# A change to a kernel

A Trainium2 kernel in raw Bass. Each change is traced through the code before it is run; then its result is given, and at the end why.

## The inputs

From the reference program:

~~~python
kernel_name = 'mk_seq_preln_d2_jaxref_r8_64d589'
~~~

The reference program's inputs, by name, type and shape:

~~~text
L0_attn_x: float32 [4, 1024, 128]
L0_attn_q_heads: float32 [128, 128]
L0_attn_k_heads: float32 [128, 128]
L0_attn_v_heads: float32 [128, 128]
L0_attn_output_proj: float32 [128, 128]
L0_ffn_Wfc_s: float32 [128, 512]
L0_ffn_bfc_s: float32 [512]
L0_ffn_Wproj_s: float32 [512, 128]
L0_ffn_bproj_s: float32 [128]
L0_ffn_Wr: float32 [128, 8]
L0_ffn_Wfc: float32 [8, 128, 512]
L0_ffn_bfc: float32 [8, 512]
L0_ffn_Wproj: float32 [8, 512, 128]
L0_ffn_bproj: float32 [8, 128]
L1_attn_Wq: float32 [128, 16, 64]
L1_attn_Wkv_down: float32 [128, 32]
L1_attn_Wk_up: float32 [32, 16, 64]
L1_attn_Wv_up: float32 [32, 16, 64]
L1_attn_Wout: float32 [16, 64, 128]
L1_ffn_gate_w: float32 [16, 128]
L1_ffn_expert_bias: float32 [16]
L1_ffn_w_gate: float32 [16, 128, 128]
L1_ffn_w_up: float32 [16, 128, 128]
L1_ffn_w_down: float32 [16, 128, 128]
L1_ffn_shared_gate_w: float32 [128, 128]
L1_ffn_shared_up_w: float32 [128, 128]
L1_ffn_shared_down_w: float32 [128, 128]
~~~

## The kernel

This version passes the check below. Parts that the changes do not touch are left out, as marked.

~~~python
from contextlib import ExitStack
import concourse.bass as bass
from concourse import mybir
F32 = mybir.dt.float32
F32R = mybir.dt.float32r
BF16 = mybir.dt.bfloat16
ALU = mybir.AluOpType
ACT = mybir.ActivationFunctionType
AXX = mybir.AxisListType.X
P = 128
D = 128
BATCH, SEQ = 4, 1024
TOK = BATCH * SEQ
TILES = TOK // P
ST = 512
NST = TOK // ST
TPS = ST // P
TPB = SEQ // P
HEADS = 16
# ... lines 20 to 22 left out
def lin(g, a, c):
    u, par = g
    return u * (2 * a) + (par * a + c)
def rounds(eng, n):
    yield 0
    with eng.Fori(1, n) as u:
        yield u
def wait_past(eng, sem, value):
    if not isinstance(value, int) or value > 0:
        eng.wait_ge(sem, value)
class Shared:
    def __init__(self, nc, ctx):
        self.nc, self.ctx = nc, ctx
        sb = lambda n, s, d: ctx.enter_context(nc.sbuf_tensor(n, s, d))
        self.ident, self.ident_bf = sb("ident", [P, P], F32), sb("ident_bf", [P, P], BF16)
        self.mask_q, self.mask_k = sb("mask_q", [P, P], BF16), sb("mask_k", [P, P], BF16)
# ... lines 39 to 41 left out
    def sem(self, name):
        return self.ctx.enter_context(self.nc.semaphore(name))
def causal_pieces():
    full, partial = [], []
    for j in range(TPB):
        for half in range(SEQ // ST):
            q0, q1 = max(j * P, half * ST), (half + 1) * ST
            if q0 < q1:
                (full if q1 - q0 == ST else partial).append((j, q0, q1))
    pieces = [[seg] for seg in full]
    while partial:
        seg = partial.pop(0)
        mate = next(s for s in partial if s[2] - s[1] + seg[2] - seg[1] == ST)
        partial.remove(mate)
        pieces.append([seg, mate])
    return pieces
PIECES = causal_pieces()
NP = len(PIECES)
def ln_stats(k, name, load=None):
    nc, sem = k.nc, k.sem
    stats_done, combined, std_ready = sem(name + "_stats"), sem(name + "_comb"), sem(name + "_std")
    x_loaded = sem(name + "_xld")
    st = k.stats
    with nc.Block() as block:
# ... lines 66 to 70 left out
        def _(dve):
            if load is not None:
                dve.wait_ge(x_loaded, 16 * 2)
            with dve.Fori(0, TILES // 4) as u:
                for t in range(4):
                    last = nc.vector.bn_stats(st[:, bass.ds(u * 4 + t, 1), :].rearrange("p o s -> p (o s)"),
# ... lines 77 to 84 left out
            mean_e, m2_e, mean_o, m2_o = (st[:, :, i] for i in (1, 2, 4, 5))
            nc.vector.tensor_tensor(k.mean[:, :], mean_e, mean_o, ALU.add).then_inc(combined, 1)
            nc.vector.tensor_tensor(k.tmp[:, :], mean_e, mean_o, ALU.subtract).then_inc(combined, 1)
            nc.vector.tensor_tensor(k.rstd[:, :], m2_e, m2_o, ALU.add).then_inc(combined, 1)
# ... lines 89 to 93 left out
            link(nc.vector.scalar_tensor_tensor(k.rstd[:, :], k.tmp[:, :], D / 4.0, k.rstd[:, :], ALU.mult, ALU.add))
            link(nc.vector.tensor_scalar(k.rstd[:, :], k.rstd[:, :], 1.0 / D, EPS, ALU.mult, ALU.add))
            dve.wait_ge(std_ready, 1)
            link(nc.vector.reciprocal(k.rstd[:, :], k.rstd[:, :]))
# ... lines 98 to 104 left out
        last = nc_ts(k, xn[:, t, :], tile)
    last.then_inc(ready, 1)
def nc_ts(k, out, tile):
    one = bass.ds(tile, 1)
    return k.nc.vector.tensor_scalar(out, k.x[:, one, :].rearrange("p o d -> p (o d)"), k.mean[:, one], k.rstd[:, one],
                                     ALU.subtract, ALU.mult)
def project_0(k, w_q, w_k, w_v, scr_q, scr_k, scr_v):
    nc, sem = k.nc, k.sem
    VW = 9
    with ExitStack() as c:
        sb = lambda n, s, d: c.enter_context(nc.sbuf_tensor(n, s, d))
        pb = lambda n: c.enter_context(nc.psum_tensor(n, [P, ST], F32))
# ... lines 117 to 121 left out
        v1 = [sb(f"p0_v{i}", [P, TPS, HEADS, VW], F32) for i in range(2)]
# ... lines 123 to 125 left out
        loaded, ones, xn_ready, xT_done, xnT_ready = (sem("p0_" + n) for n in ("ld", "ones", "xn", "xT", "xnT"))
        q_done, k_done, v_done, hi_ready, lo_ready, v_ready = (sem("p0_" + n) for n in ("q", "k", "v", "hi", "lo", "vr"))
        stored = [sem(f"p0_st{i}") for i in range(2)]
        NSTORE = 8
        with nc.Block() as block:
            @block.sync
            def _(sp):
                for dst, src in ((wq, w_q), (wk, w_k), (wv, w_v)):
                    sp.dma_start(dst[:, :], src).then_inc(loaded, 16)
                for u in rounds(sp, NST // 2):
                    for par in range(2):
                        g = (u, par)
                        cols = slice(par * ST, (par + 1) * ST)
                        for n, scr in enumerate((scr_q, scr_k)):
# ... lines 140 to 169 left out
            def _(act):
                act.wait_ge(ones, 2)
                for u in rounds(act, NST // 2):
                    for par in range(2):
                        g = (u, par)
                        act.wait_ge(xT_done, lin(g, 1, 1))
                        nc.scalar.copy(xnT[par][:, :], xT_ps[par][:, :]).then_inc(xnT_ready, 1)
                        wait_past(act, stored[par], 16 * NSTORE * u)
                        for n, done in enumerate((q_done, k_done)):
                            act.wait_ge(done, lin(g, 1, 1))
                            nc.scalar.copy(hi[par][n][:, :], qk_ps[par][n][:, :]).then_inc(hi_ready, 1)
                        act.wait_ge(v_done, lin(g, 1, 1))
                        nc.scalar.copy(v1[par][:, :, :, 0:VW - 1],
                                       v_ps[par][:, :].rearrange("p (t h c) -> p t h c", t=TPS, h=HEADS)).then_inc(v_ready, 1)
            @block.tensor
            def _(pe):
                pe.wait_ge(loaded, 48)
                for u in rounds(pe, NST // 2):
                    for par in range(2):
                        g = (u, par)
                        pe.wait_ge(xn_ready, lin(g, 1, 1))
                        for t in range(TPS):
                            last = nc.tensor.transpose(xT_ps[par][:, t * P:(t + 1) * P], xn[par][:, t, :], k.ident[:, :])
                        last.then_inc(xT_done, 1)
                        pe.wait_ge(xnT_ready, lin(g, 1, 1))
                        wait_past(pe, lo_ready, 4 * u)
                        nc.tensor.matmul(qk_ps[par][0][:, :], wq[:, :], xnT[par][:, :], start=True, stop=True).then_inc(q_done, 1)
                        nc.tensor.matmul(qk_ps[par][1][:, :], wk[:, :], xnT[par][:, :], start=True, stop=True).then_inc(k_done, 1)
                        wait_past(pe, v_ready, 2 * u)
                        for t in range(TPS):
                            last = nc.tensor.matmul(v_ps[par][:, t * D:(t + 1) * D], xnT[par][:, t * P:(t + 1) * P], wv[:, :],
                                                    start=True, stop=True)
                        last.then_inc(v_done, 1)
def attention(k, name, HG, R, VD, scale, load_q, load_k, load_v, shared_k, out):
    nc, sem = k.nc, k.sem
    NG = BATCH * HEADS // HG
# ... lines 206 to 263 stand in the diff
            with eng.Fori(1, NG // 2 - 1) as u:
                step((u, 0))
# ... lines 266 to 275 stand in the diff
                def load_T(g):
# ... lines 277 to 353 stand in the diff
            @block.tensor
            def _(pe):
# ... lines 356 to 445 stand in the diff
    NC = NHG * GW // P
    with ExitStack() as c:
        sb = lambda n, s, d: c.enter_context(nc.sbuf_tensor(name + n, s, d))
        w = w_out
        stage = [sb(f"st{i}", [P, TPS, NHG * GW], F32) for i in range(2)]
        aT = [sb(f"aT{i}", [P, NC, ST], F32) for i in range(2)]
        aT_ps = [c.enter_context(nc.psum_tensor(name + f"aps{i}", [P, ST], F32)) for i in range(4)]
        y_ps = [c.enter_context(nc.psum_tensor(name + f"y{i}", [P, ST], F32)) for i in range(2)]
        staged, turned, aT_ready, y_ready, added = (sem(name + n) for n in ("sg", "tr", "aT", "y", "add"))
        with nc.Block() as block:
            @block.gpsimd
            def _(pool):
                for u in rounds(pool, NST // 2):
                    for par in range(2):
                        wait_past(pool, turned, u * (2 * NC))
                        for t in range(TPS):
                            last = nc.gpsimd.tensor_copy(
                                stage[par][:, t, :].rearrange("p (g c) -> p g c", g=NHG),
                                attn[:, bass.ds(u * NHG, NHG), par * TPS + t, :])
                            last.then_inc(staged, 1)
            @block.tensor
            def _(pe):
                for u in rounds(pe, NST // 2):
                    for par in range(2):
                        g = (u, par)
                        pe.wait_ge(staged, lin(g, TPS, TPS))
                        for n in range(NC):
# ... lines 473 to 477 left out
                            for t in range(TPS):
                                last = nc.tensor.transpose(aT_ps[m][:, t * P:(t + 1) * P], stage[par][:, t, n * P:(n + 1) * P],
                                                           k.ident[:, :])
# ... lines 481 to 489 left out
            def _(act):
                for u in rounds(act, NST // 2):
                    for par in range(2):
                        g = (u, par)
                        wait_past(act, y_ready, u * 2)
                        for n in range(NC):
                            act.wait_ge(turned, lin(g, NC, n + 1))
                            nc.scalar.copy(aT[par][:, n, :], aT_ps[(par * NC + n) % 4][:, :]).then_inc(aT_ready, 1)
            @block.vector
            def _(dve):
                for u in rounds(dve, NST // 2):
                    for par in range(2):
# ... lines 502 to 504 left out
                        nc.vector.tensor_tensor(rows, y_ps[par][:, :].rearrange("p (t d) -> p t d", t=TPS), rows,
                                                ALU.add).then_inc(added, 1)
def route(k, name, E, K, w_router, bias_row, xnT, gateT):
    nc, sem = k.nc, k.sem
    PAD = 6 if K == 2 else 0
    LOADED = 16 if bias_row is None else 32
    TAKEN, FILL = (-1.0, 3.0) if K == 2 else (-3e38, 0.0)
    with ExitStack() as c:
        sb = lambda n, s, d: c.enter_context(nc.sbuf_tensor(name + n, s, d))
        pb = lambda n: c.enter_context(nc.psum_tensor(name + n, [P, ST], F32))
        wr = sb("wr", [P, E], F32)
        bias = sb("bias", [P, E], F32)
        held = sb("held", [P, 1], F32)
# ... lines 518 to 531 left out
        loaded, filled, xn_ready, xT_done, xs_ready, x_kept = (sem(name + n) for n in ("ld", "fl", "xn", "xT", "xs", "xk"))
        l_done, lg_ready, pr_ready, chain, g_done, g_kept, gt_ready = (
            sem(name + n) for n in ("l", "lg", "pr", "ch", "gd", "gk", "gt"))
        with nc.Block() as block:
# ... lines 536 to 541 left out
            def _(pe):
                pe.wait_ge(loaded, LOADED)
                def gates(g):
                    pe.wait_ge(gt_ready, lin(g, 1, 1))
                    for t in range(TPS):
                        last = nc.tensor.transpose(g_ps[g[1]][0:2 * E, t * P:(t + 1) * P],
                                                   gt[g[1]][:, t, :, :].rearrange("p a e -> p (a e)"), k.ident[:, :])
                    last.then_inc(g_done, 1)
                for u in rounds(pe, NST // 2):
                    for par in range(2):
                        g = (u, par)
                        pe.wait_ge(xn_ready, lin(g, 1, 1))
                        for t in range(TPS):
                            last = nc.tensor.transpose(xT_ps[par][:, t * P:(t + 1) * P], xn[par][:, t, :], k.ident[:, :])
# ... lines 556 to 563 left out
            def _(act):
                for u in rounds(act, NST // 2):
                    for par in range(2):
# ... lines 567 to 569 left out
                        nc.scalar.copy(xs[par][:, :], xT_ps[par][:, :]).then_inc(xs_ready, 1)
# ... lines 571 to 576 left out
                        nc.scalar.copy(gateT[:, bass.ds(lin(g, ST, 0), ST)], g_ps[par][0:2 * E, :]).then_inc(g_kept, 1)
# ... lines 578 to 588 left out
            def _(dve):
# ... lines 590 to 593 left out
                def steps(u, par, per):
                    g = (u, par)
                    def link(ins):
                        count[0] += 1
                        ins.then_inc(chain, 1)
                        dve.wait_ge(chain, u * per + count[0])
                    def hold():
                        nc.vector.memset(held[:, :], 0.0)
                    normalise(k, dve, xn[par], g, xn_ready)
                    logits = l_ps[par][:, 0:TPS * E].rearrange("p (t e) -> p t e", t=TPS)
                    wide = lambda a: a.unsqueeze(2).broadcast_to([P, TPS, E])
# ... lines 605 to 607 left out
                    if K == 2:
                        link(nc.vector.tensor_reduce(s, logits, AXX, ALU.max))
# ... lines 610 to 612 left out
                        for t in range(TPS):
                            n = nc.vector.max(srt[par][:, t, :], pr[par][:, t, 0:E])
                            n.then_inc(chain, 1)
                        count[0] += TPS
                        dve.wait_ge(chain, u * per + count[0])
                        link(nc.vector.tensor_copy(top[par][:, :, 0:K], srt[par][:, :, 0:K]))
                        values, chosen = pr[par], p
                    else:
                        nc.vector.tensor_copy(lg[par][:, :, :], logits).then_inc(lg_ready, 1)
                        dve.wait_ge(pr_ready, lin(g, 1, 1))
                        link(nc.vector.tensor_scalar(p, p, 1.0, None, ALU.add))
                        link(nc.vector.reciprocal(p, p))
                        link(nc.vector.tensor_tensor(sel[par][:, :, :], p, bias[:, :].unsqueeze(1).broadcast_to([P, TPS, E]), ALU.add))
                        hold()
                        for t in range(TPS):
                            nc.vector.max(top[par][:, t, :], sel[par][:, t, :]).then_inc(chain, 1)
                        count[0] += TPS
                        dve.wait_ge(chain, u * per + count[0])
                        values, chosen = sel[par], sel[par][:, :, :]
                    hold()
                    for t in range(TPS):
                        nc.vector.match_replace(rep[par][:, t, :], top[par][:, t, :], values[:, t, :], TAKEN).then_inc(chain, 1)
                    count[0] += TPS
                    dve.wait_ge(chain, u * per + count[0])
# ... lines 637 to 639 left out
                    link(nc.vector.tensor_reduce(s, r, AXX, ALU.add))
                    link(nc.vector.reciprocal(s, s))
# ... lines 642 to 654 left out
def moe_0(k, w_fc, b_fc, w_proj, b_proj, b_proj_s, xnT, gateT, sel):
    nc, sem = k.nc, k.sem
    E, NCH = 8, 4
    NE = E + 1
    NH = NE * NCH
    with ExitStack() as c:
        sb = lambda n, s, d: c.enter_context(nc.sbuf_tensor("m0_" + n, s, d))
        pb = lambda n: c.enter_context(nc.psum_tensor("m0_" + n, [P, ST], F32))
# ... lines 663 to 672 left out
        b_ps, t_ps = pb("b"), pb("t")
        loaded, split, fc_done, h_ready, y_done = (sem("m0_" + n) for n in ("ld", "sp", "fc", "h", "y"))
        gb_done, gb_ready, summed, turned, added = (sem("m0_" + n) for n in ("gd", "gb", "sum", "tr", "add"))
        NDVE = 1 + 2 * E
        with nc.Block() as block:
# ... lines 678 to 685 left out
            def _(pe):
                pe.wait_ge(loaded, 16 * (4 + 2 * NE))
                pe.wait_ge(split, 2)
                def supertile(g, u, par):
# ... lines 690 to 717 left out
                    for t in range(TPS):
                        last = nc.tensor.transpose(t_ps[:, t * P:(t + 1) * P], acc[par][:, t * P:(t + 1) * P], k.ident[:, :])
# ... lines 720 to 724 left out
            def _(act):
                act.wait_ge(loaded, 16 * (4 + 2 * NE))
                for u in rounds(act, NST // 2):
                    for par in range(2):
                        g = (u, par)
                        for n in range(NH):
# ... lines 731 to 734 left out
                            if ch == 0 and e:
                                wait_past(act, gb_done, lin(g, E, e))
                                wait_past(act, summed, lin(g, NDVE, 2 * (e - 2) if e >= 3 else 0))
                                nc.scalar.copy(gb[e % 2][:, :], b_ps[:, :]).then_inc(gb_ready, 1)
            @block.vector
            def _(dve):
# ... lines 741 to 744 left out
                def supertile(g, par):
                    n = 0
                    def step():
                        nonlocal n
                        n += 1
                        return lin(g, NDVE, n)
                    dve.wait_ge(y_done, lin(g, NE, 1))
                    wait_past(dve, turned, g[0] * 2)
                    nc.vector.tensor_scalar(acc[par][:, :], y_ps[0][:, :], bps[:, 0:1], None, ALU.add)\
# ... lines 754 to 756 left out
                    for e in range(1, NE):
# ... lines 758 to 760 left out
                        dve.wait_ge(summed, step())
                        nc.vector.tensor_tensor(acc[par][:, :], acc[par][:, :], prod[e % 2][:, :], ALU.add).then_inc(summed, 1)
                        dve.wait_ge(summed, step())
                    dve.wait_ge(turned, lin(g, 1, 1))
                    rows = k.x[:, bass.ds(lin(g, TPS, 0), TPS), :]
                    nc.vector.tensor_tensor(rows, t_ps[:, :].rearrange("p (t d) -> p t d", t=TPS), rows, ALU.add)\
# ... lines 767 to 770 left out
def absorb(k, w_qT, w_kT, w_vT, w_out, a_q, a_v):
    nc, sem = k.nc, k.sem
    HD, LD = 64, 32
    HPC = P // LD
    with ExitStack() as c:
        sb = lambda n, s: c.enter_context(nc.sbuf_tensor("ab_" + n, s, F32))
# ... lines 777 to 780 left out
        loaded, q_done, v_done, kept = (sem("ab_" + n) for n in ("ld", "q", "v", "kept"))
# ... lines 782 to 803 left out
def project_1(k, a_q, w_kv, scr_q, scr_k, scr_v):
    nc, sem = k.nc, k.sem
    LD = 32
    NC = HEADS * LD // P
    NT = NC + 1
    with ExitStack() as c:
        sb = lambda n, s, d: c.enter_context(nc.sbuf_tensor("p1_" + n, s, d))
        pb = lambda n: c.enter_context(nc.psum_tensor("p1_" + n, [P, ST], F32))
# ... lines 812 to 818 left out
        t_ps = [pb(f"t{i}") for i in range(NT)]
        v_ps = pb("v")
        loaded, ones, xn_ready, xT_done, xnT_ready, t_done, v_done, hi_ready, lo_ready, v_ready = (
            sem("p1_" + n) for n in ("ld", "ones", "xn", "xT", "xnT", "t", "v", "hi", "lo", "vr"))
        stored = [sem(f"p1_st{i}") for i in range(2)]
        NSTORE = 2 * NT + 1
        rows = [P] * NC + [LD]
        with nc.Block() as block:
# ... lines 827 to 849 left out
            def _(dve):
                for u in rounds(dve, NST // 2):
                    for par in range(2):
# ... lines 853 to 856 left out
                        for n in range(NT):
                            dve.wait_ge(hi_ready, lin(g, NT, n + 1))
                            nc.vector.tensor_tensor(lo[par][0:rows[n], n, :], t_ps[n][0:rows[n], :],
                                                    hi[par][0:rows[n], n, :].bitcast(F32), ALU.subtract).then_inc(lo_ready, 1)
            @block.scalar
            def _(act):
                act.wait_ge(ones, 2)
                for u in rounds(act, NST // 2):
                    for par in range(2):
                        g = (u, par)
                        act.wait_ge(xT_done, lin(g, 1, 1))
                        nc.scalar.copy(xnT[par][:, :], xT_ps[par][:, :]).then_inc(xnT_ready, 1)
                        wait_past(act, stored[par], u * (16 * NSTORE))
                        for n in range(NT):
                            act.wait_ge(t_done, lin(g, NT, n + 1))
                            nc.scalar.copy(hi[par][0:rows[n], n, :], t_ps[n][0:rows[n], :]).then_inc(hi_ready, 1)
                        act.wait_ge(v_done, lin(g, 1, 1))
                        nc.scalar.copy(v1[par][:, :, 0:LD], v_ps[:, 0:TPS * LD].rearrange("p (t c) -> p t c", t=TPS))\
                            .then_inc(v_ready, 1)
            @block.tensor
            def _(pe):
                pe.wait_ge(loaded, 16)
                for u in rounds(pe, NST // 2):
                    for par in range(2):
                        g = (u, par)
                        pe.wait_ge(xn_ready, lin(g, 1, 1))
                        for t in range(TPS):
                            last = nc.tensor.transpose(xT_ps[par][:, t * P:(t + 1) * P], xn[par][:, t, :], k.ident[:, :])
                        last.then_inc(xT_done, 1)
                        pe.wait_ge(xnT_ready, lin(g, 1, 1))
                        for n in range(NT):
                            wait_past(pe, lo_ready, lin(g, NT, 0) if n == NT - 1 else lin(g, NT, 0))
                            w = a_q[:, n * P:(n + 1) * P] if n < NC else wkv[:, :]
                            nc.tensor.matmul(t_ps[n][0:rows[n], :], w, xnT[par][:, :], start=True, stop=True).then_inc(t_done, 1)
# ... lines 891 to 895 left out
def moe_1(k, w_g, w_u, w_d, xnT, gateT, sel, out):
    nc, sem = k.nc, k.sem
    E = 16
    NE = E + 1
    with ExitStack() as c:
        sb = lambda n, s, d: c.enter_context(nc.sbuf_tensor("m1_" + n, s, d))
        pb = lambda n: c.enter_context(nc.psum_tensor("m1_" + n, [P, ST], F32))
# ... lines 903 to 910 left out
        b_ps, y_ps, t_ps = pb("b"), pb("y"), pb("t")
        loaded, g_done, u_done, gb_done, gb_ready, silu_ready, prod_ready, h_ready = (
            sem("m1_" + n) for n in ("ld", "g", "u", "gd", "gb", "si", "pr", "h"))
        y_done, y_kept, turned, added, stored = (sem("m1_" + n) for n in ("yd", "yk", "tr", "add", "st"))
        with nc.Block() as block:
            @block.sync
            def _(sp):
# ... lines 918 to 920 left out
                with sp.Fori(0, NST) as s:
# ... lines 922 to 926 left out
            def _(pe):
                pe.wait_ge(loaded, 48)
                def supertile(g, par):
# ... lines 930 to 951 left out
                    for t in range(TPS):
                        last = nc.tensor.transpose(t_ps[:, t * P:(t + 1) * P], y[par][:, t * P:(t + 1) * P], k.ident[:, :])
# ... lines 954 to 958 left out
            def _(act):
                for u in rounds(act, NST // 2):
                    for par in range(2):
                        g = (u, par)
                        for e in range(NE):
# ... lines 964 to 966 left out
                            if e < E:
                                act.wait_ge(gb_done, lin(g, E, e + 1))
                                wait_past(act, h_ready, lin(g, NE, max(e - 1, 0)))
                                nc.scalar.copy(gb[e % 2][:, :], b_ps[:, :]).then_inc(gb_ready, 1)
                        act.wait_ge(y_done, lin(g, 1, 1))
                        wait_past(act, turned, u * 2)
                        nc.scalar.copy(y[par][:, :], y_ps[:, :]).then_inc(y_kept, 1)
            @block.vector
            def _(dve):
                for u in rounds(dve, NST // 2):
                    for par in range(2):
# ... lines 978 to 994 left out
                        nc.vector.tensor_tensor(rows, t_ps[:, :].rearrange("p (t d) -> p t d", t=TPS), rows, ALU.add)\
                            .then_inc(added, 1)
def constants(k, sel0, sel1):
    nc, sem = k.nc, k.sem
    made, cast = sem("c_made"), sem("c_cast")
    with ExitStack() as c:
        raw = [c.enter_context(nc.sbuf_tensor(f"c_sel{n}", [s.shape[0], s.shape[1], P], F32)) for n, s in enumerate((sel0, sel1))]
        with nc.Block() as block:
            @block.gpsimd
            def _(pool):
# ... lines 1005 to 1011 left out
                for t in (k.ident, k.ident_bf):
                    nc.gpsimd.affine_select(out=t[:, :], in_=t[:, :], compare_op=ALU.not_equal, fill=1.0, base=0,
                                            pattern=[[-1, P]], channel_multiplier=1).then_inc(made, 1)
                nc.gpsimd.affine_select(out=k.mask_q[:, :], in_=k.mask_q[:, :], compare_op=ALU.is_ge, fill=MASKED, base=0,
                                        pattern=[[-1, P]], channel_multiplier=1).then_inc(made, 1)
                nc.gpsimd.affine_select(out=k.mask_k[:, :], in_=k.mask_k[:, :], compare_op=ALU.is_ge, fill=MASKED, base=0,
                                        pattern=[[1, P]], channel_multiplier=-1).then_inc(made, 1)
                n += 4
                for t in raw:
                    E = t.shape[1]
                    for part in range(2):
                        pool.wait_ge(made, n)
                        nc.gpsimd.affine_select(out=t[:, :, :], in_=t[:, :, :], compare_op=ALU.not_equal, fill=1.0, base=-part * E,
                                                pattern=[[-1, E], [0, P]], channel_multiplier=1).then_inc(made, 1)
# ... lines 1026 to 1031 left out
def transformer(nc, a, out):
    scr = lambda n, s: nc.dram_tensor(n, s, F32, kind="Internal").ap()
    q0, k0 = (scr(n, [2, BATCH, P, SEQ]) for n in ("scr_q0", "scr_k0"))
    v0 = scr("scr_v0", [BATCH, 4, P, TPB, 36])
    q1, k1 = scr("scr_q1", [2, BATCH, 512, SEQ]), scr("scr_k1", [2, BATCH, 32, SEQ])
    v1 = scr("scr_v1", [BATCH, P, TPB, 33])
    def split_rows(scr, HG, R, parts):
        def load(sp, tile, g, s):
            for n, part in enumerate(parts):
                src = scr[part].rearrange("b c n -> (b c) n")[bass.ds(lin(g, HG * R, 0), HG * R), :]
                sp.dma_start(tile[n * R:(n + 1) * R, :, :].bitcast(F32), src.rearrange("(h r) n -> r h n", h=HG)).then_inc(s, 16)
# ... lines 1043 to 1062 left out
        sb = lambda c, n, s, d=F32: c.enter_context(nc.sbuf_tensor(n, s, d))
# ... lines 1064 to 1094 left out
def load_weights(k, name, dst, src):
    loaded = k.sem(name)
# ... lines 1097 to 1130 left out
~~~

## The check

Each version is built for the chip and then run in the instruction-level simulator with its race detector on. The run must end, and the outputs must be finite and agree with the reference within bounds. A version can fail by a data race, a semaphore race, a deadlock, NaN or inf, wrong values, a read of memory that it has not written, or a refusal by the build. The simulator fills memory that was never written with NaN and refuses most reads of bytes that still belong to an earlier tile.

## Change 1, to the kernel above

~~~diff
--- before.py
+++ after.py
@@ -206,58 +206,73 @@
     CT = P // HG
     VW = VD + 1
     MROW = 96
-    KROWS = MROW
     KH = 1 if shared_k else HG
+    KI = (lambda h: 0) if shared_k else (lambda h: h)
     NSLOT = NP * HG
     NLOAD = 6
-    per_head = [[("S", h, i) for i in reversed(range(TPB))] for h in range(HG)]
-    base_units = []
+    LEAD = 6
+    DIAGONALS = [[(off, seg) for off, seg in zip((0, p[0][2] - p[0][1]), p) if seg[1] == seg[0] * P] for p in PIECES]
+    NDIAG = [sum(map(len, DIAGONALS[:p + 1])) for p in range(NP)]
+    PER_MASK = NDIAG[-1]
+    chain = []
     for h in range(HG):
-        base_units += per_head[h][:1]
-        if h:
-            base_units.append(("m", h - 1, 0))
-        base_units += per_head[h][1:]
-    base_units.append(("m", HG - 1, 0))
-    with_out = base_units[:4] + [("o", 0, 0)] + base_units[4:]
+        blocks = [("S", h, i) for i in reversed(range(TPB))]
+        chain += blocks[:1] + ([("m", h - 1, 0)] if h else []) + blocks[1:]
+    chain.append(("m", HG - 1, 0))
+    S_ORDER = {u: n for n, u in enumerate(x for x in chain if x[0] == "S")}
+    NU = len(chain)
+    start_units = [(*x, 0) for x in chain] + [(*x, 1) for x in chain[:LEAD]]
+    own = [(*x, 1) for x in chain[LEAD:]]
+    base_units = own + [(*x, 2) for x in chain[:LEAD]]
+    OUT_AT = 4
+    with_out = base_units[:OUT_AT] + [("o", 0, 0, -1)] + base_units[OUT_AT:]
     with ExitStack() as c:
         sb = lambda n, s, d: c.enter_context(nc.sbuf_tensor(name + n, s, d))
         qS = [sb(f"qS{i}", [P, HG, SEQ], F32R) for i in range(2)]
         kS = [sb(f"kS{i}", [P, KH, SEQ], F32R) for i in range(2)]
         qT = [sb(f"qT{i}", [P, HG, SEQ], F32R) for i in range(2)]
         kT = [sb(f"kT{i}", [P, KH, SEQ], F32R) for i in range(2)]
-        vst = [sb(f"v{i}", [P, TPB, HG if not shared_k else 1, VW], F32) for i in range(2)]
+        vst = [sb(f"v{i}", [P, TPB, KH, VW], F32) for i in range(2)]
         prob = [sb(f"p{i}", [P, HG, ST], F32) for i in range(2)]
         mneg = [sb(f"m{i}", [P, HG, TPB], F32) for i in range(2)]
+        mrow = [sb(f"mr{i}", [TPB, HG, P], F32R) for i in range(2)]
         osb = [sb(f"o{i}", [P, SEQ], F32) for i in range(2)]
         rec = [sb(f"rec{i}", [P, TPB, HG], F32) for i in range(2)]
         zero = sb("zero", [P, ST], BF16)
-        one = sb("one", [1, SEQ], F32)
+        bound = sb("bound", [P, P], F32)
+        one = osb[0]
         s_ps = [c.enter_context(nc.psum_tensor(name + f"S{i}", [P, SEQ], F32)) for i in range(2)]
         t_ps = [c.enter_context(nc.psum_tensor(name + f"T{i}", [P, ST], F32)) for i in range(2)]
         o_ps = c.enter_context(nc.psum_tensor(name + "O", [P, SEQ], F32))
-        init, one_set, zeroed, unit_ready, red_done, mcopy_done, out_done = (
-            sem(name + n) for n in ("init", "one", "zd", "unit", "red", "mc", "out"))
-        st_ready, exp_done, pv_done, o_copied, rec_done = (sem(name + n) for n in ("st", "exp", "pv", "oc", "rec"))
+        init, one_set, unit_ready, red_done, mcopy_done, out_done = (
+            sem(name + n) for n in ("init", "one", "unit", "red", "mc", "out"))
+        st_ready, exp_done, masked, pv_done, o_copied, rec_done = (
+            sem(name + n) for n in ("st", "exp", "mask", "pv", "oc", "rec"))
+        bounded = sem(name + "bound")
         ldS = [sem(name + f"ldS{i}") for i in range(2)]
         ldT = [sem(name + f"ldT{i}") for i in range(2)]
-        def unit_base(g):
-            if isinstance(g[0], int) and lin(g, 1, 0) == 0:
-                return NP * HG
-            return lin(g, NP * HG + 1, NP * HG - 1)
-        def unit_slot(g):
-            n = g[1] if isinstance(g[0], int) and lin(g, 1, 0) == 0 else g[1] + 1
-            return n % 2
+        row_set = [[sem(name + f"row{i}{h}") for h in range(HG)] for i in range(2)]
         def after(g, n):
             u, par = g
             return (u + (par + n) // 2, (par + n) % 2)
-        def first(g):
-            return isinstance(g[0], int) and lin(g, 1, 0) == 0
-        def final(g):
-            return isinstance(g[0], int) and lin(g, 1, 0) == NG - 1
+        def at(g, step):
+            return isinstance(g[0], int) and lin(g, 1, 0) == step
+        def unit_base(g):
+            return NU + LEAD if at(g, 0) else lin(g, NU + 1, NU + LEAD - 1)
+        def unit_slot(g):
+            return (LEAD + (g[1] if at(g, 0) else g[1] + 1)) % 2
         def units_of(g):
-            if final(g):
-                return [("o", 0, 0)]
-            return base_units if first(g) else with_out
+            if at(g, NG - 1):
+                return [("o", 0, 0, -1)]
+            if at(g, NG - 2):
+                return own[:OUT_AT] + [("o", 0, 0, -1)] + own[OUT_AT:]
+            return base_units if at(g, 0) else with_out
+        def before(g):
+            units = start_units if at(g, 0) else own if at(g, NG - 1) else base_units
+            shift = 0 if at(g, 0) else -1
+            return [(x[0], x[1], x[2], x[3] + shift) for x in units[-2:]]
+        def beside(units, slot):
+            return range(min(slot, len(units)), min(slot + 1, len(units)) if slot < NSLOT - 1 else len(units))
         def main_steps(eng, step):
             step((0, 0))
             step((0, 1))
@@ -266,10 +281,11 @@
                 step((u, 1))
             step((NG // 2 - 1, 0))
             step((NG // 2 - 1, 1))
+        END = (NG // 2 - 1, 1)
         with nc.Block() as block:
             @block.sync
             def _(sp):
-                sp.wait_ge(init, 8)
+                sp.wait_ge(init, 2 * 4)
                 def load_S(g):
                     load_q(sp, qS[g[1]], g, ldS[g[1]])
                     load_k(sp, kS[g[1]], g, ldS[g[1]])
@@ -277,77 +293,102 @@
                     load_q(sp, qT[g[1]], g, ldT[g[1]])
                     load_k(sp, kT[g[1]], g, ldT[g[1]])
                     load_v(sp, vst[g[1]], g, ldT[g[1]])
+                def set_row(g, h):
+                    sp.wait_ge(mcopy_done, lin(g, HG, h + 1))
+                    sp.dma_start(qT[g[1]][MROW:MROW + 1, h, :].bitcast(F32),
+                                 mrow[g[1]][:, h, :].bitcast(F32)).then_inc(row_set[g[1]][h], 16)
+                def step(g):
+                    if not at(g, 0) and not at(g, NG - 1):
+                        sp.wait_ge(pv_done, lin(g, NP, 0))
+                        load_T(after(g, 1))
+                    if not at(g, NG - 2) and not at(g, NG - 1):
+                        sp.wait_ge(red_done, lin(g, TPB * HG, TPB * HG))
+                        load_S(after(g, 2))
+                    if not at(g, NG - 1):
+                        for h in range(HG):
+                            set_row(after(g, 1), h)
                 load_S((0, 0))
+                load_S((0, 1))
                 load_T((0, 0))
-                load_S((0, 1))
                 load_T((0, 1))
-                def next_loads(g):
-                    sp.wait_ge(red_done, lin(g, TPB * HG, TPB * HG))
-                    load_S(after(g, 2))
-                    sp.wait_ge(pv_done, lin(g, NP, NP))
-                    load_T(after(g, 2))
-                with sp.Fori(0, NG // 2 - 1) as u:
-                    next_loads((u, 0))
-                    next_loads((u, 1))
+                for h in range(HG):
+                    set_row((0, 0), h)
+                main_steps(sp, step)
             @block.gpsimd
             def _(pool):
                 for t in (*qS, *kS, *qT, *kT):
                     nc.gpsimd.memset(t[:, :, :].bitcast(F32), 0.0).then_inc(init, 1)
+                nc.gpsimd.memset(bound[:, :], 3e38).then_inc(bounded, 1)
+                pool.wait_ge(bounded, 1)
+                nc.gpsimd.affine_select(out=bound[:, :], in_=bound[:, :], compare_op=ALU.is_ge, fill=0.0, base=0,
+                                        pattern=[[1, P]], channel_multiplier=-1).then_inc(bounded, 1)
+                pool.wait_ge(bounded, 2)
+                def step(g):
+                    for p in range(NP):
+                        if not DIAGONALS[p]:
+                            continue
+                        pool.wait_ge(exp_done, lin(g, NSLOT, (p + 1) * HG))
+                        for off, _ in DIAGONALS[p]:
+                            block_ = prob[(g[1] + p) % 2][:, :, off:off + P]
+                            nc.gpsimd.tensor_tensor(block_, block_, bound[:, :].unsqueeze(1).broadcast_to([P, HG, P]), ALU.min)\
+                                .then_inc(masked, 1)
+                main_steps(pool, step)
             @block.vector
             def _(dve):
-                nc.vector.memset(one[:, :], 1.0).then_inc(one_set, 1)
+                nc.vector.memset(one[0:1, :], 1.0).then_inc(one_set, 1)
                 nc.vector.memset(zero[:, :], 0.0).then_inc(one_set, 1)
                 dve.wait_ge(one_set, 2)
-                dve.wait_ge(init, 8)
+                dve.wait_ge(init, 2 * 4)
                 for t in kT:
                     for h in range(KH):
                         nc.vector.tensor_copy(t[MROW:MROW + 1, h, :], one[0:1, :]).then_inc(one_set, 1)
-                def consume(units, base, slot, gS, gO):
-                    n_red = 0
-                    for n, (kind, h, i) in enumerate(units):
+                def consume(units, base, slot, g):
+                    for n, (kind, h, i, ahead) in enumerate(units):
                         if kind == "m":
                             continue
+                        _, par = after(g, ahead)
                         dve.wait_ge(unit_ready, base + (n + 1))
                         buf = s_ps[(slot + n) % 2]
                         if kind == "S":
-                            nc.vector.tensor_reduce(mneg[gS[1]][:, h, i:i + 1], buf[:, 0:(i + 1) * P], AXX, ALU.max,
+                            nc.vector.tensor_reduce(mneg[par][:, h, i:i + 1], buf[:, 0:(i + 1) * P], AXX, ALU.max,
                                                     negate=True).then_inc(red_done, 1)
                         else:
+                            gO = after(g, ahead)
                             o = buf[:, :].rearrange("p (i h c) -> p i h c", i=TPB, h=HG)
-                            nc.vector.reciprocal(rec[gO[1]][:, :, :], o[:, :, :, VD]).then_inc(rec_done, 1)
+                            nc.vector.reciprocal(rec[par][:, :, :], o[:, :, :, VD]).then_inc(rec_done, 1)
                             dve.wait_ge(rec_done, lin(gO, 1, 1))
                             nc.vector.tensor_tensor(
                                 out[:, bass.ds(lin(gO, 1, 0), 1), :, :].rearrange("p o i (h c) -> p (o i) h c", h=HG),
-                                o[:, :, :, 0:VD], rec[gO[1]][:, :, :].unsqueeze(3).broadcast_to([P, TPB, HG, VD]),
+                                o[:, :, :, 0:VD], rec[par][:, :, :].unsqueeze(3).broadcast_to([P, TPB, HG, VD]),
                                 ALU.mult).then_inc(out_done, 1)
-                consume(base_units, 0, 0, (0, 0), None)
-                def step(g):
-                    consume(units_of(g), unit_base(g), unit_slot(g), after(g, 1), after(g, -1) if not first(g) else None)
-                main_steps(dve, step)
-                consume([("o", 0, 0)], unit_base((NG // 2 - 1, 1)) + 1, unit_slot((NG // 2 - 1, 1)) + 1, None, (NG // 2 - 1, 1))
+                consume(start_units, 0, 0, (0, 0))
+                main_steps(dve, lambda g: consume(units_of(g), unit_base(g), unit_slot(g), g))
+                consume([("o", 0, 0, 0)], unit_base(END) + 1, unit_slot(END) + 1, END)
             @block.scalar
             def _(act):
-                def copy_max(base, slot, n, h, gS):
+                def copy_max(base, slot, n, g, h):
                     act.wait_ge(unit_ready, base + (n + 1))
-                    nc.scalar.copy(qT[gS[1]][MROW:MROW + 1, h, :], s_ps[(slot + n) % 2][0:1, :]).then_inc(mcopy_done, 1)
-                act.wait_ge(init, 8)
-                for n, (kind, h, i) in enumerate(base_units):
+                    nc.scalar.copy(mrow[g[1]][:, h, :], s_ps[(slot + n) % 2][0:TPB, 0:P]).then_inc(mcopy_done, 1)
+                for n, (kind, h, _, ahead) in enumerate(start_units):
                     if kind == "m":
-                        copy_max(0, 0, n, h, (0, 0))
+                        copy_max(0, 0, n, (0, 0), h)
                 def step(g):
                     units = units_of(g)
                     for p in range(NP):
                         for h in range(HG):
                             slot = p * HG + h
                             act.wait_ge(st_ready, lin(g, NSLOT, slot + 1))
-                            if h == 0 and not (first(g) and p < 2):
+                            if h == 0 and not (at(g, 0) and p < 2):
                                 act.wait_ge(pv_done, lin(g, NP, p - 1))
                             nc.scalar.activation(prob[(g[1] + p) % 2][:, h, :], t_ps[slot % 2][:, :], ACT.Exp, scale=scale)\
                                 .then_inc(exp_done, 1)
-                            todo = units[slot:slot + 1] if slot < NSLOT - 1 else units[slot:]
-                            for n, (kind, hm, _) in enumerate(todo):
+                            for n in beside(units, slot):
+                                kind, hm, _, ahead = units[n]
                                 if kind == "m":
-                                    copy_max(unit_base(g), unit_slot(g), slot + n, hm, after(g, 1))
+                                    gm = after(g, ahead)
+                                    if not at(gm, 1):
+                                        act.wait_ge(row_set[gm[1]][hm], gm[0] * 16)
+                                    copy_max(unit_base(g), unit_slot(g), n, gm, hm)
                     act.wait_ge(pv_done, lin(g, NP, NP))
                     nc.scalar.copy(osb[g[1]][:, :], o_ps[:, :]).then_inc(o_copied, 1)
                 main_steps(act, step)
@@ -356,90 +397,81 @@
                 pe.wait_ge(one_set, 2 + 2 * KH)
                 for b in range(SEQ // ST):
                     nc.tensor.matmul(o_ps[:, b * ST:(b + 1) * ST], zero[:, 0:P], zero[:, :], start=True, stop=True)
-                def unit(units, base, slot, n, gS, gO, before):
-                    kind, h, i = units[n]
-                    prev = units[n - 2] if n >= 2 else before[n] if before else None
+                def unit(units, last_units, base, slot, n, g):
+                    kind, h, i, ahead = units[n]
+                    gU = after(g, ahead)
+                    prev = units[n - 2] if n >= 2 else last_units[n] if last_units else None
                     if prev is not None:
-                        back = 0 if n >= 2 else 1
+                        gP = after(g, prev[3])
                         if prev[0] == "S":
-                            order = [x for x in base_units if x[0] == "S"].index(prev)
-                            pe.wait_ge(red_done, lin(gS, TPB * HG, order + 1 - back * TPB * HG))
+                            pe.wait_ge(red_done, lin(gP, TPB * HG, S_ORDER[prev[:3]] + 1))
                         elif prev[0] == "m":
-                            pe.wait_ge(mcopy_done, lin(gS, HG, prev[1] + 1 - back * HG))
+                            pe.wait_ge(mcopy_done, lin(gP, HG, prev[1] + 1))
                         else:
-                            pe.wait_ge(out_done, lin(gO, 1, 1))
+                            pe.wait_ge(out_done, lin(gP, 1, 1))
                     buf = s_ps[(slot + n) % 2]
                     if kind == "S":
-                        if n == 0:
-                            pe.wait_ge(ldS[gS[1]], 16 * NLOAD + gS[0] * (16 * NLOAD))
+                        if (h, i) == (0, TPB - 1):
+                            pe.wait_ge(ldS[gU[1]], gU[0] * (16 * NLOAD) + 16 * NLOAD)
                         w = (i + 1) * P
-                        q = qS[gS[1]][0:KROWS, h, i * P:(i + 1) * P]
+                        q = qS[gU[1]][0:MROW, h, i * P:(i + 1) * P]
                         for c0 in range(0, w, ST):
                             c1 = min(c0 + ST, w)
-                            nc.tensor.matmul(buf[:, c0:c1], q, kS[gS[1]][0:KROWS, 0 if shared_k else h, c0:c1],
-                                             start=True, stop=c1 < w)
+                            nc.tensor.matmul(buf[:, c0:c1], q, kS[gU[1]][0:MROW, KI(h), c0:c1], start=True, stop=c1 < w)
                         last = nc.tensor.matmul(buf[:, i * P:w], k.ident_bf[:, :], k.mask_q[:, :], start=False, stop=True)
                     elif kind == "m":
-                        done = [x for x in base_units if x[0] == "S"].index(("S", h, 0)) + 1
-                        pe.wait_ge(red_done, lin(gS, TPB * HG, done))
+                        pe.wait_ge(red_done, lin(gU, TPB * HG, S_ORDER[("S", h, 0)] + 1))
+                        last = nc.tensor.transpose(buf[0:TPB, 0:P], mneg[gU[1]][:, h, :], k.ident[:, :])
+                    else:
+                        pe.wait_ge(o_copied, lin(gU, 1, 1))
                         for b in range(TPB):
-                            last = nc.tensor.transpose(buf[0:1, b * P:(b + 1) * P], mneg[gS[1]][:, h, b:b + 1], k.ident[:, :])
-                    else:
-                        pe.wait_ge(o_copied, lin(gO, 1, 1))
-                        for b in range(TPB):
-                            last = nc.tensor.transpose(buf[:, b * P:(b + 1) * P], osb[gO[1]][:, b * P:(b + 1) * P], k.ident[:, :])
+                            last = nc.tensor.transpose(buf[:, b * P:(b + 1) * P], osb[gU[1]][:, b * P:(b + 1) * P], k.ident[:, :])
                     last.then_inc(unit_ready, 1)
-                for n in range(len(base_units)):
-                    unit(base_units, 0, 0, n, (0, 0), None, None)
+                for n in range(len(start_units)):
+                    unit(start_units, None, 0, 0, n, (0, 0))
                 order = [seg for piece in PIECES for seg in piece]
                 opens = {b: next(s for s in order if s[1] // ST == b) for b in range(SEQ // ST)}
                 closes = {b: [s for s in order if s[1] // ST == b][-1] for b in range(SEQ // ST)}
                 def values(g, p):
-                    pe.wait_ge(exp_done, lin(g, NSLOT, (p + 1) * HG))
-                    if p == 0 and not first(g):
-                        wait_past(pe, o_copied, lin(g, 1, 0))
+                    if DIAGONALS[p]:
+                        pe.wait_ge(masked, lin(g, PER_MASK, NDIAG[p]))
+                    else:
+                        pe.wait_ge(exp_done, lin(g, NSLOT, (p + 1) * HG))
+                    if p == 0 and not at(g, 0):
+                        pe.wait_ge(o_copied, lin(g, 1, 0))
                     off = 0
                     for seg in PIECES[p]:
                         j, q0, q1 = seg
                         for h in range(HG):
-                            last = nc.tensor.matmul(
-                                o_ps[h * CT:h * CT + VW, q0:q1], vst[g[1]][:, j, 0 if shared_k else h, :],
-                                prob[(g[1] + p) % 2][:, h, off:off + q1 - q0],
-                                start=opens[q0 // ST] == seg, stop=closes[q0 // ST] == seg)
+                            last = nc.tensor.matmul(o_ps[h * CT:h * CT + VW, q0:q1], vst[g[1]][:, j, KI(h), :],
+                                                    prob[(g[1] + p) % 2][:, h, off:off + q1 - q0],
+                                                    start=opens[q0 // ST] == seg, stop=closes[q0 // ST] == seg)
                         off += q1 - q0
                     last.then_inc(pv_done, 1)
                 def step(g):
                     units = units_of(g)
-                    gS, gO = after(g, 1), after(g, -1) if not first(g) else None
-                    pe.wait_ge(ldT[g[1]], 16 * (NLOAD + 1) + g[0] * (16 * (NLOAD + 1)))
+                    pe.wait_ge(ldT[g[1]], g[0] * (16 * (NLOAD + 1)) + 16 * (NLOAD + 1))
                     for p in range(NP):
                         for h in range(HG):
                             slot = p * HG + h
                             if p == 0:
-                                pe.wait_ge(mcopy_done, lin(g, HG, h + 1))
-                            if not (first(g) and slot < 2):
+                                pe.wait_ge(row_set[g[1]][h], g[0] * 16 + 16)
+                            if not (at(g, 0) and slot < 2):
                                 pe.wait_ge(exp_done, lin(g, NSLOT, slot - 1))
-                            buf, off = t_ps[slot % 2], 0
+                            off = 0
                             for j, q0, q1 in PIECES[p]:
-                                diagonal = q0 == j * P
-                                last = nc.tensor.matmul(buf[:, off:off + q1 - q0],
-                                                        kT[g[1]][0:MROW + 1, 0 if shared_k else h, j * P:(j + 1) * P],
-                                                        qT[g[1]][0:MROW + 1, h, q0:q1], start=True, stop=not diagonal)
-                                if diagonal:
-                                    last = nc.tensor.matmul(buf[:, off:off + P], k.ident_bf[:, :], k.mask_k[:, :],
-                                                            start=False, stop=True)
+                                last = nc.tensor.matmul(t_ps[slot % 2][:, off:off + q1 - q0],
+                                                        kT[g[1]][0:MROW + 1, KI(h), j * P:(j + 1) * P],
+                                                        qT[g[1]][0:MROW + 1, h, q0:q1], start=True, stop=True)
                                 off += q1 - q0
                             last.then_inc(st_ready, 1)
-                            todo = range(slot, slot + 1) if slot < NSLOT - 1 else range(slot, len(units))
-                            for n in todo:
-                                if n < len(units):
-                                    unit(units, unit_base(g), unit_slot(g), n, gS, gO, base_units[-2:])
+                            for n in beside(units, slot):
+                                unit(units, before(g), unit_base(g), unit_slot(g), n, g)
                         if p:
                             values(g, p - 1)
                     values(g, NP - 1)
                 main_steps(pe, step)
-                g = (NG // 2 - 1, 1)
-                unit([("m", 0, 0), ("m", 0, 0), ("o", 0, 0)][2:], 0, unit_slot(g) + 1, 0, None, g, None)
+                unit([("o", 0, 0, 0)], None, 0, unit_slot(END) + 1, 0, END)
 def project_out(k, name, attn, w_out, NHG):
     nc, sem = k.nc, k.sem
     GW = attn.shape[3]
~~~

### Trace

1. Hunks in order.
   - Constants: `LEAD = 6`, `DIAGONALS`, `NDIAG`, `chain`, and four-part units with an `ahead` offset.
   - Buffers: `mrow`, `bound`, `one = osb[0]`. Semaphores `masked`, `bounded`, `row_set` are added; `zeroed` is removed.
   - Counting helpers: `at`, `unit_base`, `unit_slot`, `units_of`, `before`, `beside`.
   - SP: `set_row` DMAs the max row into `qT` row 96, and the loads are reordered.
   - Pool: `bound` is built, then diagonal blocks of `prob` are clamped with `min`.
   - DVE: `consume` takes its group from `ahead`.
   - ACT: `copy_max` writes `mrow`.
   - PE: `unit` uses `S_ORDER`, one `[8, 128]` transpose per `m`, no `mask_k` matmul, and waits on `masked` and `row_set`.

2. Pieces. TPB = 8 and ST = 512 give six full segments: (0,0,512), (0,512,1024), (1,..), (2,..), (3,..), (4,512,1024). The partial pairs are (1,3), (2,6), (5,7). So NP = 9. Diagonals sit in pieces 0, 5, 6, 7, 8 with counts 1, 1, 2, 2, 2. `NDIAG` = 1,1,1,1,1,2,4,6,8 and `PER_MASK` = 8. The offset of a second segment is the first one's length, which matches `off += q1 - q0`.

3. Does the clamp mask correctly? `bound` keeps 3e38 where q - k >= 0 and is filled with 0 elsewhere, so `min` zeroes exactly k > q, even if the exp there overflowed. Pool touches only SBUF here. Pool waits `exp_done` for the whole piece and PE waits `masked` at `lin(g, 8, NDIAG[p])`, the full count for that piece. ACT rewrites the same `prob` two pieces later, after `pv_done` at `lin(g, NP, p - 1)`, and that PV matmul had waited for `masked`. The two `bound` instructions are separated by `pool.wait_ge(bounded, 1)`. Closed.

4. `one = osb[0]`: DVE copies row 0 into `kT` and increments `one_set`. PE waits `one_set >= 2 + 2 * KH` before any matmul, and ACT's first write of `osb[0]` follows `pv_done`. Closed.

5. Row 96 of `qT`. `set_row(after(g, 1), h)` follows `sp.wait_ge(pv_done, lin(g, NP, 0))`, so group g-1, the previous user of that buffer, is finished. In step 0 the target is fresh, after `init` 8. PE waits `row_set` at `g[0] * 16 + 16`, one DMA per group, head and parity. ACT reuses `mrow` only after `row_set >= gm[0] * 16`, that is, after all earlier DMAs from that buffer. `osb`, `mrow` and `bound` change the space by little: 4 KiB of `one` goes, and with HG = 4 (suggested by `scr_v0`'s width 36 = 4 * 9) `mrow` adds 4 KiB and `bound` 512 bytes.

6. Loads. Step g >= 1 loads T for g+1 after PV of g-1. Step g loads S for g+2 after `red_done` reaches `(g+1) * TPB * HG`, the end of group g's reductions. Those reductions finished on work PE issued in step g-1 or earlier. The lead units of g+2 come at the end of PE's step g, and wait for `ldS`. No cycle appears in the middle.

7. Unit lists. `chain` has NU = HG * 8 + HG = 9 * HG entries, 36 for HG = 4. `start_units` has NU + 6 = 42. Step 0 uses `base_units`: own 30 + lead 6 = 36. Steps 1 to NG-3 use `with_out`: 37. Step NG-2 uses `own[:4] + o + own[4:]`: 31. Step NG-1 uses `[("o", 0, 0, -1)]`: 1. A last `unit` follows the steps: 1.

8. Does `unit_base` agree with these counts? For g = 0 it is `NU + LEAD` = 42, as emitted. For g = 1 it is `lin(g, NU + 1, NU + LEAD - 1)` = 37 + 41 = 78, and 42 + 36 = 78 was emitted. For g = 2 it is 74 + 41 = 115 = 78 + 37. With NG = 64 / 4 = 16, g = 14 gives 14 * 37 + 41 = 559, and emission gives 78 + 13 * 37 = 559. Correct so far.

9. For g = 15 = NG-1 the formula gives 15 * 37 + 41 = 596. Step 14 emitted only 31 units, because the six lead units of a group 16 do not exist: `if at(g, NG - 2): return own[:OUT_AT] + ...`. The count before step 15 is therefore 559 + 31 = 590. `unit_base` has a case for step 0 only and none for NG-1.
   - DVE in step 15 runs `dve.wait_ge(unit_ready, base + (n + 1))` = 597.
   - PE increments `unit_ready` once in step 15 (591) and once after it (592). Its only increment is `last.then_inc(unit_ready, 1)`.
   - The final value is 592, which is NG * (NU + 1), so 597 is never reached.

10. Is step 14 really given the short list? `main_steps` calls `step((NG // 2 - 1, 0))` with an integer u, and `at` compares `lin((7, 0), 1, 0)` = 14 with NG - 2 = 14. True. `Fori(1, NG // 2 - 1)` covers u = 1 to 6, hence steps 2 to 13. The gap is LEAD = 6 whatever HG is: for HG = 2, NG = 32 and NU = 18 the base is 31 * 19 + 23 = 612, while 32 * 18 + 30 = 606 were emitted and the total ends at 608. The wait is for 613.

11. Could the shortfall be only in one engine's view? PE uses `base` only as an argument and never waits on `unit_ready`. ACT waits on it only for `m`, and step NG-1 has none. DVE alone meets it, and its closing `consume` asks for 596 + 1 + 1 = 598, also beyond 592. Slot parity survives, since 6 is even, so buffers still alternate properly and no PSUM overlap comes first.

12. Remaining reuse checks. At a step start `before(g)` shifts `ahead` by -1, so at g = 1 the previous units are lead units of group 2, seen as ahead 1. `S_ORDER[prev[:3]] + 1` with that group gives the right `red_done`. `mneg` for g+2 is rewritten only after group g's `m` units, which are long past. The last PE `unit` has no previous unit, but its buffer held group NG-1's last `m` row, and PE waited `row_set` for that head in step NG-1, which follows `mcopy_done`. For the row DMA, a `[8, 128]` source into a `[1, 1024]` row has equal element counts; the Trainium skill does not say how the builder treats that shape difference.

13. Weighing. Data ordering of the clamp, the row DMA and the buffers closes. The unit count does not: DVE in the last step of the first attention waits for a value six too high, on every schedule. PE, ACT, Pool and SP can drain, while the Vector engine stays at that wait and the block never ends. An earlier build refusal over the row DMA's shapes is only a small possibility. The forecast is a hang.

Verdict before the run: it deadlocks (chance of passing: 3 in 100).

### Result

The version was refused by the build.

~~~text
AssertionError: tensor_tensor on nc.gpsimd: min with in0 dt.float32, in1 dt.float32 and out dt.float32 has no Pool-engine datapath: with a floating-point out the Pool engine runs only pow, or add, subtract and mult on floating-point inputs (neuron-cc: NCC_IBIR766 "the Pool engine only supports pow/add/subtract/mult for float TensorTensor", or NCC_IXCG966 / NCC_IXCG083 when in0 is a 32- or 64-bit integer); use nc.vector.tensor_tensor
  line 317, in attention: @block.gpsimd
  line 335, in _: main_steps(pool, step)
  line 277, in main_steps: step((0, 0))
  line 333, in step: nc.gpsimd.tensor_tensor(block_, block_, bound[:, :].unsqueeze(1).broadcast_to([P, HG, P]), ALU.min)\
~~~

## Trying a fix

The build refuses `nc.gpsimd.tensor_tensor` with `ALU.min`: a floating-point Pool tensor_tensor runs only pow, add, subtract and mult. Change 1 set it off by replacing the `mask_k` matmul with this clamp. A repair that keeps the masking on Pool must zero k > q after Exp; mult by a 0/1 tile would turn an inf from Exp into NaN. `affine_select`, which Pool already runs for `bound`, writes 0.0 there directly, keeps the work on Pool with the same `masked` counts, and makes `bound` needless. It is the only printed Pool `min`. Behind the refusal stands the fault of steps 8 to 10: at NG-1 `unit_base` counts six units that step NG-2 never emits, 596 against 15 * 37 + 35 = 590 for HG = 4. It is mended in the same patch.

~~~diff
--- before.py
+++ after.py
@@ -240,5 +240,4 @@
         rec = [sb(f"rec{i}", [P, TPB, HG], F32) for i in range(2)]
         zero = sb("zero", [P, ST], BF16)
-        bound = sb("bound", [P, P], F32)
         one = osb[0]
         s_ps = [c.enter_context(nc.psum_tensor(name + f"S{i}", [P, SEQ], F32)) for i in range(2)]
@@ -249,5 +248,4 @@
         st_ready, exp_done, masked, pv_done, o_copied, rec_done = (
             sem(name + n) for n in ("st", "exp", "mask", "pv", "oc", "rec"))
-        bounded = sem(name + "bound")
         ldS = [sem(name + f"ldS{i}") for i in range(2)]
         ldT = [sem(name + f"ldT{i}") for i in range(2)]
@@ -259,5 +257,5 @@
             return isinstance(g[0], int) and lin(g, 1, 0) == step
         def unit_base(g):
-            return NU + LEAD if at(g, 0) else lin(g, NU + 1, NU + LEAD - 1)
+            return NU + LEAD if at(g, 0) else lin(g, NU + 1, NU - 1 + (0 if at(g, NG - 1) else LEAD))
         def unit_slot(g):
             return (LEAD + (g[1] if at(g, 0) else g[1] + 1)) % 2
@@ -319,9 +317,4 @@
                 for t in (*qS, *kS, *qT, *kT):
                     nc.gpsimd.memset(t[:, :, :].bitcast(F32), 0.0).then_inc(init, 1)
-                nc.gpsimd.memset(bound[:, :], 3e38).then_inc(bounded, 1)
-                pool.wait_ge(bounded, 1)
-                nc.gpsimd.affine_select(out=bound[:, :], in_=bound[:, :], compare_op=ALU.is_ge, fill=0.0, base=0,
-                                        pattern=[[1, P]], channel_multiplier=-1).then_inc(bounded, 1)
-                pool.wait_ge(bounded, 2)
                 def step(g):
                     for p in range(NP):
@@ -331,6 +324,6 @@
                         for off, _ in DIAGONALS[p]:
                             block_ = prob[(g[1] + p) % 2][:, :, off:off + P]
-                            nc.gpsimd.tensor_tensor(block_, block_, bound[:, :].unsqueeze(1).broadcast_to([P, HG, P]), ALU.min)\
-                                .then_inc(masked, 1)
+                            nc.gpsimd.affine_select(out=block_, in_=block_, compare_op=ALU.is_ge, fill=0.0, base=0,
+                                                    pattern=[[0, HG], [1, P]], channel_multiplier=-1).then_inc(masked, 1)
                 main_steps(pool, step)
             @block.vector
~~~

The select keeps q - k >= 0 in every head and fills the rest with 0.0, one `masked` increment per diagonal as before. With base 590, DVE waits for 591 and finally 592, which PE reaches; removing an even six leaves the slot parity right. SP's block was traced before Pool's, so the row DMA was already accepted at tracing. Remaining risk: later build checks, left-out lines, or a race in the row and load ordering. Chance of passing: 77 in 100.

The patched version passed the check.

The run confirms that the patched version builds, ends and gives outputs within the bounds in the simulator; it was not run on a chip. The patch cures both faults, keeps the masking on Pool and gives up only the `bound` tile with its semaphore. No run tested the `unit_base` hunk alone, so its need rests on the count. The printed code shows no further place to mend.

## Why change 1 failed

The rule comes from the message: with a floating-point output, Pool's `tensor_tensor` admits four operations and `min` is not among them. The operands `prob` and `bound` are declared F32. Before the change the diagonal was masked on PE, by adding `k.mask_k` into PSUM ahead of Exp, so Pool did no arithmetic on `prob`.

The second rule is one of counting: a closed form for a cumulative semaphore must follow each step whose list differs in length. Before the change no units of the group after next were emitted ahead in a step, and each step before the last emitted the same `NP * HG`, plus one "o" after step 0, so the old base held at NG-1 as well.

On a chip. The build refuses this version, so no program exists and nothing reaches a chip.

The trace in hindsight. Step 3 went wrong. It settled what `min` computes and noted "Pool touches only SBUF here", but never asked whether Pool has `ALU.min` for float32 tensors. Step 13 then named only the shapes of the row DMA as a possible build refusal; the message does not object to them, and the patched version passed with that DMA unchanged.

The count in steps 8 to 11 is a second fault by the code. It never ran, because the build stopped first, and the patched version corrects it in the same patch. Step 13 made this hang the forecast, yet a build refusal precedes any wait.

To carry over. When a change adds an elementwise instruction on Pool, check the pair of ALU operation and dtype against what that engine accepts, apart from its memory and its arithmetic. A float32 `min` in `nc.gpsimd.tensor_tensor` is refused, whatever later waits would do.
